# Graph network layer with edge network, count-matrix aggregation and masked attention

A Trainium2 kernel in raw Bass, and a series of changes to it. Each change is traced through the code, then its result is given.

Five instruction streams, one per engine queue, run through numbered stages; `stage_start` waits until every semaphore in `done` has reached the stage's count. GpSimd gathers node rows for the edges into four slots of `gat`, which SP stores to `a_edges`, while PE builds an edge-count matrix that goes to `c_parts` as two bf16 halves. Later stages stream blocks of 128 rows or, transposed, 128 columns of `c_parts` through the five slots of `c_ring`, with `c_loaded` counting loads and `c_used` counting the slots PE has finished. In pass 3 the Vector engine also reads the transposed blocks, writes 0 or `MASKED` into two slots of `new_mask`, and ACT stores them to `masks`, paced by `mask_made` and `mask_stored`. The attention stage reloads `masks` through a five-slot ring before its row maxima, exponentials and weighted sums.

## The inputs

The reference program's inputs, by name, type and shape:

~~~text
x: float32 [3125, 128]
src: int32 [100000]
dst: int32 [100000]
L0_gnn_W1: float32 [128, 256]
L0_gnn_b1: float32 [128]
L0_gnn_g1: float32 [128]
L0_gnn_be1: float32 [128]
L0_gnn_W2: float32 [128, 128]
L0_gnn_b2: float32 [128]
L0_gnn_g2: float32 [128]
L0_gnn_be2: float32 [128]
L1_gnn_W_fwd: float32 [128, 128]
L1_gnn_b_fwd: float32 [128]
L1_gnn_W_bwd: float32 [128, 128]
L1_gnn_b_bwd: float32 [128]
L2_gnn_Wi: float32 [128, 128]
L2_gnn_bi: float32 [128]
L2_gnn_A: float32 [128, 128]
L2_gnn_Wp: float32 [128, 130]
L3_gnn_Wq: float32 [128, 128]
L3_gnn_bq: float32 [128]
L3_gnn_Wk: float32 [128, 128]
L3_gnn_bk: float32 [128]
L3_gnn_Wv: float32 [128, 128]
L3_gnn_bv: float32 [128]
L3_gnn_Wo: float32 [128, 128]
L3_gnn_bo: float32 [128]
~~~

## The kernel

This version passes the check below. Parts that the changes do not touch are left out, as marked.

~~~python
import concourse.bass as bass
from concourse import mybir
from contextlib import ExitStack
P = 128
N = 3125
NB = -(-N // P)
NP = NB * P
E = 100000
GE = 512
NG = -(-E // GE)
EP = NG * GE
NT = EP // P
UE = 2 * GE
NU = EP // UE
PE_EDGES = 256
NPAIR = EP // PE_EDGES
WP = 98
LAST = E - (NG - 1) * GE
EPS = 1e-5
CENTER = NP // 2
CW = 400
NC = NP // CW
BANK = 512
CHUNKS = [(c, min(BANK, NP - c)) for c in range(0, NP, BANK)]
H = 8
HD = P // H
QUADS = 2
HQ = H // QUADS
HW = 32
QK_SLOTS = ((0, 0), (0, 1), (1, 0), (1, 1), (0, 2), (2, 0))
KQK = len(QK_SLOTS) * HD
MASKED = -1e30
HALVES = (slice(0, 3 * BANK), slice(3 * BANK, NP))
SC = 5
GNN_LAYERS = 4
PAIR0 = 512
VISIT0 = 64
RING = 5
def gnn(nc, ins, out):
    f32, bf16, f16, i32 = mybir.dt.float32, mybir.dt.bfloat16, mybir.dt.float16, mybir.dt.int32
    ALU = mybir.AluOpType
    ACT = mybir.ActivationFunctionType
    AX = mybir.AxisListType
    ds = bass.ds
    a_table = nc.dram_tensor("a_table", (NP, P), f32).ap()
    a_edges = nc.dram_tensor("a_edges", (NG, P, GE), f32).ap()
    r1_edges = nc.dram_tensor("r1_edges", (P, EP), f32).ap()
    c_parts = nc.dram_tensor("c_parts", (2 * NP, NP), bf16).ap()
    masks = nc.dram_tensor("masks", (NP, NP), bf16).ap()
    pair_rows = nc.dram_tensor("pair_rows", (2, WP, NPAIR // WP), i32).ap()
    unit_rows = nc.dram_tensor("unit_rows", (2, WP, NU // WP), i32).ap()
    block_rows = nc.dram_tensor("block_rows", (2, NB), i32).ap()
    qk_parts = nc.dram_tensor("qk_parts", (6, P, NP), bf16).ap()
    head_sums = nc.dram_tensor("head_sums", (QUADS, P, NP), f32).ap()
    flag_row = nc.dram_tensor("flag_row", (P, 1), f32).ap()
# ... lines 56 to 58 left out
    with ctx:
        def sem(name):
            return ctx.enter_context(nc.semaphore(name))
        at = [-(-nc.sbuf_base // 64) * 64]
        size = {f32: 4, i32: 4, bf16: 2, f16: 2}
        def sb(name, shape, dt):
            n = size[dt]
            for s in shape[1:]:
                n *= s
            t = nc.alloc_sbuf_tensor_at(name, shape, dt, offset=at[0])
            at[0] += -(-n // 64) * 64
            assert at[0] <= nc.sbuf_usable_end, (name, at[0])
            return t
# ... lines 72 to 75 left out
        W = {n: sb(n, [P, a.shape[1]], f32) for n, a in ins.items() if n[0] == "W"}
        V = {n: sb(n, [P, 1], f32) for n, a in ins.items() if n[0] == "v"}
# ... lines 78 to 109 left out
        after_b = at[0]
        at[0] = base
        c_hi = sb("c_hi", [P, NP], bf16)
        c_lo = sb("c_lo", [P, NP], bf16)
        over = sb("over", [P, NB], f32)
        over_out = sb("over_out", [P, NP], bf16)
        over1 = sb("over1", [P, 1], f32)
        overrow = sb("overrow", [1, P], f32)
        gat = sb("gat", [P, 4, GE], f32)
        gidx = sb("gidx", [P, 4, 4], i32)
        assert at[0] <= after_b - 3 * NP * 2
        at[0] = after_b
        one_src = sb("one_src", [P, 2, 2, NP], bf16)
        one_dst = sb("one_dst", [P, 2, 2, P], bf16)
        at[0] = base
        a_in = sb("a_in", [P, 2, UE], f32)
        r1 = sb("r1", [P, 2, UE], f32)
        stats = sb("stats", [P, NG, 6], f32)
        w2s = sb("w2s", [P, P], f32)
# ... lines 129 to 143 left out
        nd = sb("nd", [P, NB, 3], f32)
        weff = sb("weff", [P, P], f32)
        wtmp = sb("wtmp", [P, 4, P], f32)
        hT_start = at[0]
        hT = sb("hT", [P, NP], f32)
        assert c_ring_end <= after_b - 3 * NP * 2 and hT_start >= after_b
        dd = sb("dd", [P, NP], f32)
        dsr = sb("dsr", [P, NP], f32)
        q2 = sb("q2", [P, NP], f32)
        new_mask = sb("new_mask", [P, 2, NP], bf16)
        at[0] = base
        selh = sb("selh", [H, P], f32)
        bv_bc = sb("bv_bc", [P, P], f32)
        qp = sb("qp", [P, HQ, NP], bf16)
        kp = sb("kp", [P, HQ, NP], bf16)
        vaug = sb("vaug", [P, NB, H, HW], f32)
        attn = at[0]
        parts3 = sb("parts3", [P, 3, NP], bf16)
        parts3k = sb("parts3k", [P, 3, NP], bf16)
# ... lines 163 to 179 left out
        psum = ctx.enter_context(nc.psum_tensor("psum", [P, 8 * BANK], f32))
        def bank(j, n=BANK):
            return psum[:, j * BANK:j * BANK + n]
        done = {e: sem(f"{e}_stages") for e in ("sp", "pool", "act", "dve", "pe")}
        loaded = sem("loaded")
        step = {e: sem(f"{e}_steps") for e in ("act", "dve", "pe", "pool")}
        held = {e: sem(f"{e}_held") for e in ("act", "dve", "pe", "pool", "sp")}
        steps = dict.fromkeys(step, 0)
        passed = dict.fromkeys(done, 0)
        names = ("root_asked root_made ln_dve ln_psum ln_sq lims_ready lims_stored rows_back windows_ready "
                 "windows_stored windows_back ab_taken a_stored over1_ready over_stored over_back h1_psum bv_back "
                 "qk_parts_ready qk_stored mask_used mask_made m_rows_ready m_rows_stored full_ready sums_back out_sb "
                 "out_stored consts_ready row_sb r1_made bn2_ready agg_added agg_taken vaug_ready "
                 "pw_ready ab_ready slot_free c_made c_stored chunk_free over_ready halves_psum halves_taken "
                 "bn1_ready w2_psum agg_done agg_psum node_psum node_taken nd_psum nd_sb gcn_sum gcn_relu "
                 "weff_sum weff_abs hT_psum hT_ready asym_psum asym_taken delta_ready tanh_ready bq_ready qk_psum "
                 "qk_scaled m_rows_psum ex_ready pw_free o_stored o_ready pv_taken sc_psum h_parts x_ready "
                 "one_ready deg_psum deg_taken visit_free visit_ready w2_ready agg_ready agg_sum weff_ready "
                 "hT_next s_free s_psum m_parts_ready attn_ready attn_psum wo_psum out_psum").split()
        S = {n: sem(n) for n in names}
        gathered = [sem(f"gathered{s}") for s in range(4)]
        a_staged = [sem(f"a_staged{s}") for s in range(4)]
        gat_free = [sem(f"gat_free{s}") for s in range(4)]
        a_loaded = [sem(f"a_loaded{s}") for s in range(2)]
        dst_loaded = [sem(f"dst_loaded{s}") for s in range(2)]
        dst_used = [sem(f"dst_used{s}") for s in range(2)]
        r1_stored = [sem(f"r1_stored{s}") for s in range(2)]
        r1_loaded = [sem(f"r1_loaded{s}") for s in range(2)]
        h2_psum = {n: sem(f"h2_psum{n}") for n in (3, 4)}
        h2_taken = {n: sem(f"h2_taken{n}") for n in (3, 4)}
        packed = sem("packed")
        mask_stored = [sem(f"mask_stored{s}") for s in range(2)]
        mask_loaded = [sem(f"mask_loaded{r}") for r in range(RING)]
        raw_loaded = [sem(f"raw_loaded{r}") for r in range(2)]
        c_loaded = [sem(f"c_loaded{s}") for s in range(RING)]
        S["c_used"] = sem("c_used")
        def after(eng, s, n):
            if not (isinstance(n, int) and n <= 0):
                eng.wait_ge(s, n)
        def hold(name, eng, s, n):
            eng.wait_ge(s, n)
            eng.sem_inc(held[name], 1)
        def unit(eng, g):
            word = eng.value_load(unit_tab[0:1, 3, ds(g, 1)], min_val=0, max_val=(VISIT0 + NB * NU) * 1024)
            def number(value, least, most):
                return nc.s_assert_within(eng.snap(value), least, most)
            return (number(word & 31, 0, NB - 1), number((word >> 5) & 31, 1, NB),
                    number(word >> 10, 0, VISIT0 + NB * NU))
        def slot_again(n, slots, j, u):
            before = u - slots if u >= slots else max(w for w in range(n) if w % slots == u % slots) - n
            return j * n + (before + 1 + n)
        def stepped(name, eng, i):
            steps[name] += 1
            i.then_inc(step[name], 1)
            eng.wait_ge(step[name], steps[name])
        def stage_end(name, eng, last):
            if last is None:
                eng.sem_inc(done[name], 1)
            else:
                last.then_inc(done[name], 1)
        def stage_start(name, eng):
            passed[name] += 1
            for e in done:
                eng.wait_ge(done[e], passed[name])
        roots = dict(act=0, dve=0)
        def root_act(act, to, of, bias):
            n = roots["act"] = roots["act"] + 1
            act.wait_ge(S["root_asked"], n)
            nc.scalar.activation(to, of, ACT.Sqrt, bias=bias).then_inc(S["root_made"], 1)
        def root_dve(dve, to):
            n = roots["dve"] = roots["dve"] + 1
            dve.sem_inc(S["root_asked"], 1)
            dve.wait_ge(S["root_made"], n)
            stepped("dve", dve, nc.vector.reciprocal(to, to))
# ... lines 254 to 270 left out
        def norm_act(act):
            n = norms["act"] = norms["act"] + 1
            act.wait_ge(S["ln_dve"], 3 * n - 1)
            nc.scalar.activation(z[:, :], y[:, :], ACT.Square).then_inc(S["ln_sq"], 1)
            act.wait_ge(S["ln_psum"], 3 * n - 1)
            root_act(act, rstd[:, :], bank(7, NB), eps1[:, 0:1])
# ... lines 277 to 287 left out
        def _(sp):
            sp.dma_start(x[:, 0:N], ins["xT"]).then_inc(loaded, 16)
            for name in list(W) + list(V):
                sp.dma_start((W if name in W else V)[name][:, :], ins[name]).then_inc(loaded, 16)
            sp.dma_start(src_i[:, :], ins["src_cols"]).then_inc(loaded, 16)
            sp.dma_start(dst_i[:, :], ins["dst_cols"]).then_inc(loaded, 16)
            sp.dma_start(edge_order[:, :], ins["dst_rows"].rearrange("a (p e) -> (a p) e", p=WP)).then_inc(loaded, 16)
# ... lines 295 to 314 left out
            with sp.Fori(0, NG // 4) as i:
                for s in range(4):
                    sp.wait_ge(gathered[s], 64 * i + 64)
                    sp.dma_start(a_edges[ds(4 * i + s, 1)].rearrange("o p e -> (o p) e"),
                                 gat[:, s, :]).then_inc(a_staged[s], 16)
                    if s:
                        sp.wait_ge(a_staged[s - 1], 16 * i + 16)
                        sp.sem_inc(gat_free[s - 1], 1)
                sp.wait_ge(a_staged[3], 16 * i + 16)
                sp.sem_inc(gat_free[3], 1)
            sp.wait_ge(S["over1_ready"], 1)
            with nc.allow_non_contiguous_dma(reason="a column of 128 numbers"):
                sp.dma_start(flag_row, over1[:, :]).then_inc(S["over_stored"], 16)
            sp.wait_ge(S["over_stored"], 16)
            sp.dma_start(overrow[:, :], flag_row.rearrange("p o -> o p")).then_inc(S["over_back"], 16)
            stage_end("sp", sp, None)
            def load_counts(q, transposed, masked_too=False):
                with sp.Fori(0, steps_sp) as i:
                    for r in range(RING):
                        hold("sp", sp, S["c_used"], steps_sp * (RING * q) + i * RING + (r + 1))
                        if masked_too:
                            hold("sp", sp, S["mask_made"], i * RING + (r + 1))
                        if transposed:
                            sp.dma_start_transpose(
                                c_ring[:, r, :],
                                c_parts[ds((i // RING) * NP, NP), ds((i % RING) * (RING * P) + r * P, P)]
                            ).then_inc(c_loaded[r], 16)
                        else:
                            sp.dma_start(c_ring[:, r, :], c_parts[ds(i * (RING * P) + r * P, P), :]
                                         ).then_inc(c_loaded[r], 16)
            stage_start("sp", sp)
            steps_sp = sp.value_load(parts_tab[0:1, 0:1], min_val=RING, max_val=2 * RING)
            load_counts(0, False)
            load_counts(1, True)
            load_counts(2, False)
            stage_end("sp", sp, None)
            stage_start("sp", sp)
            def fetch(i):
                for s in range(2):
# ... lines 354 to 364 left out
            def fetch_r1(i):
                for s in range(2):
                    after(sp, h2_psum[4], 2 * i + s - 1)
                    sp.dma_start(a_in[:, s, :], r1_edges[:, ds((2 * i + s) * UE, UE)]).then_inc(r1_loaded[s], 16)
            fetch_r1(0)
            with sp.Fori(1, NU // 2) as i:
                fetch_r1(i)
            stage_end("sp", sp, None)
            stage_start("sp", sp)
            load_counts(3, True, True)
            sp.wait_ge(S["mask_made"], RING + NB)
            load_counts(4, False)
            stage_end("sp", sp, None)
            stage_start("sp", sp)
            for q in range(5, 5 + GNN_LAYERS):
                load_counts(q, True)
            stage_end("sp", sp, None)
            stage_start("sp", sp)
            sp.dma_start(bv_bc[:, :], ins["v_bv"].rearrange("p o -> o p").broadcast_to([P, P])).then_inc(S["bv_back"], 16)
            sp.wait_ge(S["qk_parts_ready"], 1)
            for m in range(3):
                sp.dma_start(qk_parts[m], parts3[:, m, :]).then_inc(S["qk_stored"], 16)
                sp.dma_start(qk_parts[3 + m], parts3k[:, m, :]).then_inc(S["qk_stored"], 16)
            sp.wait_ge(S["qk_stored"], 96)
            stage_end("sp", sp, None)
            for quad in range(QUADS):
                stage_start("sp", sp)
                with sp.Fori(0, NB // RING) as i:
                    for r in range(RING):
                        hold("sp", sp, S["mask_used"], i * RING + r + 1 + quad * NB)
                        sp.dma_start(mask[:, r, :], masks[ds(i * (RING * P) + r * P, P), :]
                                     ).then_inc(mask_loaded[r], 16)
                sp.wait_ge(S["m_rows_ready"], quad + 1)
                for hh in range(HQ):
                    sp.dma_start(kp[KQK:KQK + 3, hh, :], m_rows[3 * hh:3 * hh + 3, :]).then_inc(S["m_rows_stored"], 16)
                sp.wait_ge(S["m_rows_stored"], 16 * HQ * (quad + 1))
                stage_end("sp", sp, None)
                stage_start("sp", sp)
                with sp.Fori(0, NC) as j:
                    for w in range(NB // SC):
                        hold("sp", sp, S["full_ready"], slot_again(NB // SC, 2, j, w) + quad * NC * (NB // SC))
# ... lines 406 to 412 left out
            for h in range(H):
                quad, row = h // HQ, (h % HQ) * HW
                sp.dma_start(y[h * HD:(h + 1) * HD, :], head_sums[quad, row:row + HD, :]).then_inc(S["sums_back"], 16)
                sp.dma_start(z[h:h + 1, :], head_sums[quad, row + HD:row + HD + 1, :]).then_inc(S["sums_back"], 16)
            stage_end("sp", sp, None)
            stage_start("sp", sp)
            for b in range(NB):
                rows = min(P, N - b * P)
                sp.wait_ge(S["out_sb"], b + 1)
                sp.dma_start(out[b * P:b * P + rows, :], y[0:rows, b * P:(b + 1) * P]).then_inc(S["out_stored"], 16)
            sp.wait_ge(S["out_stored"], 16 * NB)
        @block.gpsimd
        def _(pool):
# ... lines 426 to 428 left out
            for m in (identf, identb):
                g.affine_select(out=m[:, :], in_=m[:, :], compare_op=ALU.not_equal, fill=1.0, base=0,
                                pattern=[[-1, P]], channel_multiplier=1)
            pool.wait_ge(loaded, 16 * len(ins))
            for m, sign in ((W["Wp"], 1), (W["WpT"], -1)):
                g.affine_select(out=m[:, :], in_=m[:, :], compare_op=ALU.is_ge, fill=0.0, base=-1,
# ... lines 435 to 440 left out
                   allow_small_or_imprecise_dtypes=True)
            g.iota(win[:, 0, :], pattern=[[-1, NPAIR]], base=NPAIR, channel_multiplier=0,
                   allow_small_or_imprecise_dtypes=True)
            g.iota(win[:, 1, :], pattern=[[1, NPAIR]], base=1, channel_multiplier=0,
                   allow_small_or_imprecise_dtypes=True)
            g.iota(iota[:, :], pattern=[[1, NP]], base=-CENTER, channel_multiplier=0,
                   allow_small_or_imprecise_dtypes=True).then_inc(S["consts_ready"], 1)
            stage_end("pool", pool, None)
            stage_start("pool", pool)
            def gather(i):
                for s in range(4):
                    after(pool, gat_free[s], i)
                    g.tensor_copy(gidx[:, s, :], src_i[:, ds(16 * i + 4 * s, 4)]).then_inc(S["row_sb"], 1)
                    hold("pool", pool, S["row_sb"], 4 * i + s + 1)
                    for k in range(4):
                        g.indirect_dma_start(gat[:, s, k * P:(k + 1) * P], None, a_table,
                                             bass.IndirectOffsetOnAxis(ap=gidx[:, s, k:k + 1], axis=0)
                                             ).then_inc(gathered[s], 16)
            gather(0)
            with pool.Fori(1, NG // 4) as i:
                gather(i)
            stage_end("pool", pool, None)
            for n in range(2, 7):
                stage_start("pool", pool)
                if n == 3:
                    def keep_r1(i):
                        for s in range(2):
                            hold("pool", pool, S["r1_made"], 2 * i + s + 1)
                            pool.dma_start(r1_edges[:, ds((2 * i + s) * UE, UE)], r1[:, s, :]).then_inc(r1_stored[s], 16)
                    with pool.Fori(0, NU // 2) as i:
# ... lines 471 to 473 left out
                if n == 4:
                    pool.wait_ge(S["bn2_ready"], 1)
                    pool.sem_inc(S["agg_added"], VISIT0)
                    def add_sums(i):
                        for s in range(2):
                            first, end, before = unit(pool, 2 * i + s)
                            with pool.Fori(first, end) as b:
                                hold("pool", pool, S["agg_taken"], before + b + 1)
                                hold("pool", pool, S["agg_added"], before + b)
                                g.tensor_tensor(y[:, ds(b * P, P)], y[:, ds(b * P, P)], visit_sum[:, :], ALU.add
                                                ).then_inc(S["agg_added"], 1)
                    with pool.Fori(0, NU // 2) as i:
                        add_sums(i)
# ... lines 487 to 490 left out
                                                  base=0, pattern=[[1, P]], channel_multiplier=-HD))
            stepped("pool", pool, g.affine_select(out=selh[:, :], in_=selh[:, :], compare_op=ALU.is_ge, fill=0.0,
                                                  base=HD - 1, pattern=[[-1, P]], channel_multiplier=HD))
            stepped("pool", pool, g.memset(qp[KQK:P, :, :], 1.0))
            stepped("pool", pool, g.memset(vaug[:, :, :, :], 0.0))
            g.memset(vaug[:, :, :, HD:HD + 1], 1.0).then_inc(S["vaug_ready"], 1)
            stage_end("pool", pool, None)
            for quad in range(QUADS):
                stage_start("pool", pool)
                stage_end("pool", pool, None)
                stage_start("pool", pool)
                if not quad:
                    pool.sem_inc(S["full_ready"], NB // SC)
                with pool.Fori(0, NC) as j:
                    for w in range(NB // SC):
                        uses = sum(1 for k in range(NB // SC) if k % 2 == w % 2)
                        hold("pool", pool, raw_loaded[w % 2], j * (32 * uses) + 32 * (w // 2 + 1) + quad * NC * 32 * uses)
                        hold("pool", pool, S["pw_ready"],
                             slot_again(NB // SC, 3, j, w) * (2 * SC) + quad * NC * 2 * NB)
                        g.tensor_tensor(c_full[:, w % 3, :, :], c_raw[:, w % 2, 0, :, :], c_raw[:, w % 2, 1, :, :],
                                        ALU.add).then_inc(S["full_ready"], 1)
                stage_end("pool", pool, None)
            stage_start("pool", pool)
# ... lines 514 to 516 left out
        def _(act):
# ... lines 518 to 527 left out
            with act.Fori(0, NB) as b:
# ... lines 529 to 533 left out
                act.wait_ge(S["c_made"], 8 * b + 8)
                act.dma_start(c_parts[ds(b * P, P), :], c_hi[:, :]).then_inc(S["c_stored"], 16)
                act.wait_ge(S["chunk_free"], 8 * b + 8)
                act.dma_start(c_parts[ds(b * P + NP, P), :], c_lo[:, :]).then_inc(S["c_stored"], 16)
                a.activation(over_out[:, :], c_lo[:, :], ACT.Square, accum_out=over[:, ds(b, 1)]
                             ).then_inc(S["over_ready"], 1)
# ... lines 540 to 553 left out
            def relu1(i, s):
                after(act, h2_psum[3], 2 * i + s - 1)
                after(act, r1_stored[s], 16 * i)
                act.wait_ge(S["h1_psum"], 2 * i + s + 1)
                a.activation(r1[:, s, :], psum[:, s * UE:(s + 1) * UE], ACT.Relu, scale=vec[:, 4:5],
                             bias=vec[:, 5:6]).then_inc(S["r1_made"], 1)
            relu1(0, 0)
            relu1(0, 1)
# ... lines 562 to 569 left out
            for k in range(GE // P):
                last = a.activation(row3[:, k * P:(k + 1) * P], bank(7)[0:3, 0:P], ACT.Copy)
            last.then_inc(S["bn2_ready"], 1)
            def relu2(i, s):
                after(act, S["agg_done"], 2 * i + s - 1)
                act.wait_ge(h2_psum[4], 2 * i + s + 1)
                a.activation(u[:, s, :], psum[:, s * UE:(s + 1) * UE], ACT.Relu).then_inc(h2_taken[4], 1)
            def take_sums(i, s):
                first, end, before = unit(act, 2 * i + s)
                with act.Fori(first, end) as b:
                    act.wait_ge(S["agg_added"], before + b)
                    act.wait_ge(S["agg_psum"], before + b + 2)
                    a.activation(visit_sum[:, :], bank(4, P), ACT.Copy).then_inc(S["agg_taken"], 1)
            act.sem_inc(S["agg_taken"], VISIT0)
            relu2(0, 0)
# ... lines 585 to 594 left out
            def messages(q, width, scales):
                for b in range(NB):
                    act.wait_ge(S["node_psum"], q * NB + b + 1)
                    for m, (to, factor) in enumerate(scales):
                        o = (b % 4) * BANK + m * P
                        last = a.activation(to[:, b * P:(b + 1) * P], psum[:, o:o + P], ACT.Copy,
                                            scale=nd[:, b, factor:factor + 1])
                    last.then_inc(S["node_taken"], 1)
            stage_start("act", act)
            act.wait_ge(S["nd_psum"], 1)
            a.activation(nd[:, :, :].rearrange("p b j -> p (b j)"), bank(7, 3 * NB), ACT.Copy
                         ).then_inc(S["nd_sb"], 1)
            act.wait_ge(S["nd_sb"], 1)
            messages(0, 2 * P, ((hn, 0), (hT, 1)))
            for b in range(NB):
                act.wait_ge(S["mask_made"], RING + b + 1)
                act.dma_start(masks[b * P:(b + 1) * P, :], new_mask[:, b % 2, :]).then_inc(mask_stored[b % 2], 16)
            for s in range(2):
                act.wait_ge(mask_stored[s], 16 * len(range(s, NB, 2)))
            act.wait_ge(S["gcn_sum"], 1)
            a.activation(y[:, :], y[:, :], ACT.Relu, bias=vec[:, 8:9]).then_inc(S["gcn_relu"], 1)
            norm_act(act)
            stage_end("act", act, None)
            stage_start("act", act)
            act.wait_ge(S["weff_sum"], 1)
            a.activation(wtmp[:, 0, :], weff[:, :], ACT.Abs, accum_out=vec[:, 9:10]).then_inc(S["weff_abs"], 1)
            act.wait_ge(S["hT_psum"], 1)
            a.activation(hT[:, :], psum[:, 0:NP], ACT.Relu, bias=V["v_bi"][:, 0:1]).then_inc(S["hT_ready"], 1)
# ... lines 623 to 639 left out
            for quad in range(QUADS):
# ... lines 641 to 646 left out
                act.wait_ge(S["m_rows_psum"], quad + 1)
                a.activation(m_rows[:, :], psum[0:HQ * 3, 0:NP], ACT.Copy).then_inc(S["m_rows_ready"], 1)
                stage_end("act", act, None)
                stage_start("act", act)
# ... lines 651 to 653 left out
                def sums_out(j):
                    act.wait_ge(S["pw_free"], j * pairs + (2 + quad * NC) * pairs)
                    after(act, S["o_stored"], 16 * (j + quad * NC))
                    a.activation(o_sb[:, :], bank(6, CW), ACT.Copy).then_inc(S["o_ready"], 1)
                    hold("act", act, S["o_ready"], j + 1 + quad * NC)
                    act.sem_inc(S["pv_taken"], 1)
                    act.dma_start(head_sums[quad, :, ds(j * CW, CW)], o_sb[:, :]).then_inc(S["o_stored"], 16)
# ... lines 661 to 680 left out
        def _(dve):
            v = nc.vector
            def do(i):
                stepped("dve", dve, i)
            def split_col(col):
                do(v.tensor_copy(col_b[:, 0:1], col))
                do(v.tensor_tensor(col_f[:, 4:5], col, col_b[:, 0:1], ALU.subtract))
                do(v.tensor_copy(col_b[:, 1:2], col_f[:, 4:5]))
                do(v.tensor_tensor(col_f[:, 5:6], col_f[:, 4:5], col_b[:, 1:2], ALU.subtract))
                do(v.tensor_copy(col_b[:, 2:3], col_f[:, 5:6]))
                do(v.tensor_copy(col_f[:, 0:3], col_b[:, 0:3]))
            def split(parts, whole, at=slice(0, NP)):
                do(v.tensor_copy(parts[:, 0, at], whole[:, at]))
                do(v.tensor_tensor(whole[:, at], whole[:, at], parts[:, 0, at], ALU.subtract))
                do(v.tensor_copy(parts[:, 1, at], whole[:, at]))
                do(v.tensor_tensor(whole[:, at], whole[:, at], parts[:, 1, at], ALU.subtract))
                do(v.tensor_copy(parts[:, 2, at], whole[:, at]))
            def split_messages(whole, taken):
                for i in range(NB // RING):
                    if taken is not None:
                        dve.wait_ge(S["node_taken"], taken + (i + 1) * RING)
                    split(hp, whole, slice(i * RING * P, (i + 1) * RING * P))
                    dve.sem_inc(S["h_parts"], 1)
                dve.sem_inc(S["h_parts"], NB // RING)
            dve.wait_ge(loaded, 16 * len(ins))
            do(v.memset(x[:, N:NP], 0.0))
            do(v.memset(z[:, N:NP], 0.0))
# ... lines 708 to 721 left out
            dve.wait_ge(S["rows_back"], 64)
            dve.wait_ge(S["consts_ready"], 1)
            do(v.tensor_scalar(win[:, 2, :], pair_bc[:, 0, :], nodeid[0:NB, 0:1], None, ALU.is_le))
            do(v.tensor_scalar(win[:, 3, :], pair_bc[:, 1, :], nodeid[0:NB, 0:1], None, ALU.is_ge))
# ... lines 726 to 735 left out
            def visits(tab, n, start):
                do(v.memset(rowf[:, 0, 0:n], 1.0))
                do(v.tensor_tensor(rowf[:, 1, 0:n], tab[:, 1, :], tab[:, 0, :], ALU.subtract))
                do(v.tensor_tensor_scan(rowf[:, 2, 0:n], rowf[:, 0, 0:n], rowf[:, 1, 0:n], 0.0, ALU.mult, ALU.add))
                do(v.tensor_tensor(rowf[:, 3, 0:n], rowf[:, 2, 0:n], tab[:, 1, :], ALU.subtract))
                do(v.tensor_scalar(tab[:, 2, :], rowf[:, 3, 0:n], float(start), None, ALU.add))
# ... lines 742 to 761 left out
            def window(eng, b):
                first = eng.value_load(block_tab[0:1, 0, ds(b, 1)], min_val=0, max_val=NPAIR - 2)
                end = eng.value_load(block_tab[0:1, 1, ds(b, 1)], min_val=2, max_val=NPAIR)
                before = eng.value_load(block_tab[0:1, 2, ds(b, 1)], min_val=PAIR0 - NPAIR, max_val=PAIR0 + NB * NPAIR)
                return first, end, before
            def rest_of_counts(b):
                for j in range(NC):
                    dve.wait_ge(S["c_made"], 8 * b + j + 1)
                    v.tensor_tensor(c_lo[:, j * CW:(j + 1) * CW], bank(j, CW), c_hi[:, j * CW:(j + 1) * CW],
                                    ALU.subtract).then_inc(S["chunk_free"], 1)
            def count_block(b):
                first, end, before = window(dve, b)
                one_hots(b, first, before)
                if not isinstance(b, int):
                    rest_of_counts(b + -1)
                with dve.Fori(first + 1, end) as p:
                    one_hots(b, p, before)
# ... lines 779 to 787 left out
            do(v.tensor_scalar(overrow[:, 0:1], overrow[:, 0:1], 0.0, 5.0, ALU.is_gt, ALU.mult))
            v.tensor_scalar(parts_tab[:, 0:1], overrow[:, 0:1], 5.0, None, ALU.add).then_inc(done["dve"], 1)
            def batch_norm(gain, shift, bias, to):
                root_dve(dve, vec[:, 3:4])
                do(v.tensor_tensor(vec[:, to:to + 1], vec[:, 3:4], gain, ALU.mult))
                do(v.tensor_tensor(vec[:, 2:3], vec[:, 2:3], bias, ALU.add))
                do(v.tensor_tensor(vec[:, 2:3], bias, vec[:, 2:3], ALU.subtract))
                do(v.tensor_tensor(vec[:, 2:3], vec[:, 2:3], vec[:, to:to + 1], ALU.mult))
                do(v.tensor_tensor(vec[:, to + 1:to + 2], shift, vec[:, 2:3], ALU.add))
            stage_start("dve", dve)
            def weigh(half, degrees, to):
                do(v.tensor_tensor(hT[:, :], half[:, :], degrees[:, :], ALU.mult))
                do(v.tensor_reduce(out=vec[:, to:to + 1], in_=hT[:, :], op=ALU.add, axis=AX.X))
                do(v.tensor_tensor(hT[:, :], hT[:, :], half[:, :], ALU.mult))
                do(v.tensor_reduce(out=vec[:, to + 1:to + 2], in_=hT[:, :], op=ALU.add, axis=AX.X))
# ... lines 803 to 837 left out
            dve.sem_inc(S["bn1_ready"], 1)
            def count(g, k, s, last=GE):
                dve.wait_ge(h2_psum[3], k + 1)
                for half, n in ((0, GE), (1, last)):
                    i = v.bn_stats(stats[:, ds(2 * g + half, 1), :].rearrange("p o s -> p (o s)"),
                                   bank(4 + 2 * s + half, n))
                i.then_inc(h2_taken[3], 1)
            def pass1(i):
                for s in range(2):
# ... lines 847 to 849 left out
                    with dve.Fori(first, end) as b:
                        dve.wait_ge(S["visit_free"], before + b + 1)
                        v.tensor_scalar(oht[:, ds((before + b) & 1, 1), :].rearrange("p o e -> p (o e)"),
                                        dst_bc[:, s, :], nodeid[:, ds(b, 1)], None,
                                        ALU.is_equal).then_inc(S["visit_ready"], 1)
                    after(dve, dst_used[s], i)
                    v.memset(vec[:, 30 + s:31 + s], 0.0).then_inc(dst_used[s], 1)
# ... lines 857 to 886 left out
            with dve.Fori(1, NU // 2) as i:
                pass2(i)
            first, end, before = unit(dve, NU - 1)
            dve.wait_ge(S["agg_added"], before + end)
            do(v.tensor_tensor(y[:, :], y[:, :], x[:, :], ALU.add))
            norm_dve(dve)
            stage_start("dve", dve)
            do(v.tensor_tensor(vec[:, 8:9], V["v_bf"][:, 0:1], V["v_bb"][:, 0:1], ALU.add))
            split_messages(hn, 0)
            dve.sem_inc(S["mask_made"], RING)
            steps_dve = dve.value_load(parts_tab[0:1, 0:1], min_val=RING, max_val=2 * RING)
            for b in range(NB):
                dve.wait_ge(c_loaded[b % RING], steps_dve * (16 * 3) + (b // RING + 1) * 16)
                after(dve, mask_stored[b % 2], 16 * (b // 2))
                v.tensor_scalar(new_mask[:, b % 2, :], c_ring[:, b % RING, :], 0.0, MASKED, ALU.is_equal,
                                ALU.mult).then_inc(S["mask_made"], 1)
            for s in range(2):
                dve.wait_ge(mask_stored[s], 16 * len(range(s, NB, 2)))
            dve.sem_inc(S["mask_made"], NB)
            dve.wait_ge(S["agg_sum"], 1)
            do(v.tensor_tensor(y[:, :], psum[:, 0:NP], dd[:, :], ALU.mult))
            split_messages(hT, None)
            dve.wait_ge(S["agg_sum"], 2)
            do(v.tensor_tensor(z[:, :], psum[:, 0:NP], dsr[:, :], ALU.mult))
            do(v.tensor_tensor(y[:, :], y[:, :], z[:, :], ALU.add))
            dve.sem_inc(S["gcn_sum"], 1)
            dve.wait_ge(S["gcn_relu"], 1)
            do(v.tensor_tensor(y[:, :], y[:, :], x[:, :], ALU.add))
# ... lines 915 to 946 left out
            dve.wait_ge(S["bv_back"], 16)
            dve.wait_ge(S["vaug_ready"], 1)
            for b in range(NB):
                dve.wait_ge(S["node_psum"], (1 + GNN_LAYERS) * NB + b + 1)
# ... lines 951 to 954 left out
            stage_end("dve", dve, None)
            for quad in range(QUADS):
                stage_start("dve", dve)
                if not quad:
                    dve.sem_inc(S["mask_used"], RING)
                    dve.sem_inc(S["s_free"], 2)
                halves = 2 * HQ
                with dve.Fori(0, NB // RING) as i:
                    for r in range(RING):
                        hold("dve", dve, mask_loaded[r], 16 * i + 16 + quad * (16 * NB // RING))
                        for n in range(halves):
                            o = (n % 2) * 4 * BANK
                            hold("dve", dve, S["s_free"], i * (RING * halves) + r * halves + n + 1 + quad * NB * halves)
                            hold("dve", dve, S["s_psum"], i * (RING * halves) + r * halves + n + 1 + quad * NB * halves)
                            v.tensor_tensor_reduce(
                                out=masked[:, n % 2, :].rearrange("p (c t) -> p c t", c=4),
                                in0=psum[:, o:o + 4 * BANK].rearrange("p (c t) -> p c t", c=4)[:, :, 0:CW],
                                in1=mask[:, r, (n % 2) * 4 * CW:(n % 2 + 1) * 4 * CW].rearrange("p (c t) -> p c t", c=4),
                                scale=1.0, scalar=-3e38, op0=ALU.add, op1=ALU.max,
                                accum_out=mx[:, n:n + 1]).then_inc(S["s_free"], 1)
                        hold("dve", dve, S["s_free"], i * (RING * halves) + (r + 1) * halves + 2 + quad * NB * halves)
                        v.tensor_reduce(out=mxs[:, ds(i * RING + r, 1), :].rearrange("p o h -> p (o h)"),
                                        in_=mx[:, :].rearrange("p (h c) -> p h c", c=2), op=ALU.max,
                                        axis=AX.X).then_inc(S["mask_used"], 1)
                        hold("dve", dve, S["mask_used"], i * RING + r + 1 + RING + quad * NB)
                do(v.tensor_scalar(mtmp[:, :, :], mxs[:, :, :], MASKED / 2, -1.0, ALU.is_gt, ALU.mult))
# ... lines 981 to 992 left out
                with dve.Fori(0, NC) as j:
                    for n in range(pairs):
                        w = (n // 2) // SC
                        if n % (2 * SC) == 0:
                            dve.wait_ge(S["full_ready"], j * (NB // SC) + w + 1 + (quad * NC + 1) * (NB // SC))
                        dve.wait_ge(S["ex_ready"], j * pairs + n + 1 + (quad * NC + 1) * pairs)
                        dve.wait_ge(S["pw_free"], slot_again(pairs, 4, j, n) + quad * NC * pairs)
# ... lines 1000 to 1006 left out
            stage_start("dve", dve)
            dve.wait_ge(S["sums_back"], 16 * 2 * H)
            do(v.tensor_scalar(z[0:H, :], z[0:H, :], 0.5, None, ALU.max))
            do(v.reciprocal(z[0:H, :], z[0:H, :]))
# ... lines 1011 to 1018 left out
            for b in range(NB):
                dve.wait_ge(S["out_psum"], b + 1)
                v.tensor_copy(y[:, b * P:(b + 1) * P], bank(b % 4, P)).then_inc(S["out_sb"], 1)
        @block.tensor
        def _(pe):
            t = nc.tensor
            pe.wait_ge(loaded, 16 * len(ins))
            pe.wait_ge(S["x_ready"], 1)
            for b in range(NB):
                after(pe, S["ab_taken"], b - 3)
                o = (b % 4) * BANK
                t.matmul(psum[:, o:o + 2 * P], z[:, b * P:(b + 1) * P], W["W1"][:, :],
                         start=True, stop=True).then_inc(S["ab_ready"], 1)
            pe.wait_ge(S["consts_ready"], 1)
            stage_end("pe", pe, None)
            stage_start("pe", pe)
            pe.sem_inc(S["slot_free"], 2 * PAIR0 + 4)
            def window_pe(b):
                first = pe.value_load(block_tab[0:1, 0, ds(b, 1)], min_val=0, max_val=NPAIR - 2)
                end = pe.value_load(block_tab[0:1, 1, ds(b, 1)], min_val=2, max_val=NPAIR)
                before = pe.value_load(block_tab[0:1, 2, ds(b, 1)], min_val=PAIR0 - NPAIR, max_val=PAIR0 + NB * NPAIR)
                return first, end, before
            def count_tile(slot, s, j, start):
                return t.matmul(bank(j, CW), one_dst[:, ds(slot, 1), s, :].rearrange("p o n -> p (o n)"),
                                one_src[:, ds(slot, 1), s, j * CW:(j + 1) * CW].rearrange("p o n -> p (o n)"),
                                start=start, stop=True, skip_group_check=True)
# ... lines 1045 to 1065 left out
            def aggregate(q, parts, messages=None):
                def chunk(i):
                    if messages is not None:
                        pe.wait_ge(S["h_parts"], i + (1 + messages * (2 * NB // RING)))
                    for r in range(RING):
                        pe.wait_ge(c_loaded[r], steps_pe * (16 * q) + (i * 16 + 16))
                        first = r * P if isinstance(i, int) else (i % RING) * (RING * P) + r * P
                        new = isinstance(i, int) and r == 0
                        for m in range(len(parts)):
                            weights = parts[m][:, ds(first, P)] if len(parts) > 1 else parts[m]
                            for c, w in CHUNKS:
                                last = t.matmul(psum[:, c:c + w], weights, c_ring[:, r, c:c + w],
                                                start=new and m == 0, stop=True, skip_group_check=not (new and m == 0))
                        last.then_inc(S["c_used"], 1)
                chunk(0)
                with pe.Fori(1, steps_pe) as i:
                    chunk(i)
            def node_rows(q, features, weights, width, halves=None):
                for b in range(NB):
# ... lines 1085 to 1089 left out
                    t.matmul(psum[:, o:o + width], features[:, b * P:(b + 1) * P], weights[:, 0:width],
                             start=True, stop=True).then_inc(S["node_psum"], 1)
            def feature_rows(weights, features, ready):
                for c, w in CHUNKS:
                    last = t.matmul(psum[:, c:c + w], weights[:, :], features[:, c:c + w], start=True, stop=True)
                last.then_inc(ready, 1)
# ... lines 1096 to 1130 left out
            def layer2(i, s):
                pe.wait_ge(S["r1_made"], 2 * i + s + 1)
                after(pe, h2_taken[3], 2 * i + s - 1)
                for half in range(2):
                    last = t.matmul(bank(4 + 2 * s + half), W["W2T"][:, :], r1[:, s, half * GE:(half + 1) * GE],
                                    start=True, stop=True)
                last.then_inc(h2_psum[3], 1)
# ... lines 1138 to 1286 left out
_INS = ["x", "src", "dst", "L0_gnn_W1", "L0_gnn_b1", "L0_gnn_g1", "L0_gnn_be1", "L0_gnn_W2", "L0_gnn_b2", "L0_gnn_g2",
# ... lines 1288 to 1290 left out
def kernel(**inputs):
# ... lines 1292 to 1296 left out
    def edges(e):
        padded = _np.full((EP,), NP - 1, e.dtype)
        padded[:E] = e
        return padded
# ... lines 1301 to 1330 left out
    for name, array in laid.items():
        array = _np.ascontiguousarray(array)
        arrays[f"in_{name}"] = array
        ins[name] = nc.dram_tensor(f"in_{name}", array.shape, _mybir.dt.from_np(array.dtype), kind="ExternalInput").ap()
    out = nc.dram_tensor("out_x", (N, P), _mybir.dt.float32, kind="ExternalOutput").ap()
# ... lines 1336 to 1339 left out
~~~

## The check

Each version is built for the chip and then run in the instruction-level simulator with its race detector on. The run must end, and the outputs must be finite and agree with the reference within bounds. A version can fail by a data race (a PSUM bank conflict among them), a semaphore race, a deadlock, NaN or inf, wrong values, a read of memory that it has not written, or a refusal by the build. The simulator fills memory that was never written with NaN and refuses most reads of bytes that still belong to an earlier tile.

## Change 1, to the kernel above

~~~diff
--- before.py
+++ after.py
@@ -447,18 +447,13 @@
                    allow_small_or_imprecise_dtypes=True).then_inc(S["consts_ready"], 1)
             stage_end("pool", pool, None)
             stage_start("pool", pool)
-            def gather(i):
-                for s in range(4):
-                    after(pool, gat_free[s], i)
-                    g.tensor_copy(gidx[:, s, :], src_i[:, ds(16 * i + 4 * s, 4)]).then_inc(S["row_sb"], 1)
-                    hold("pool", pool, S["row_sb"], 4 * i + s + 1)
-                    for k in range(4):
-                        g.indirect_dma_start(gat[:, s, k * P:(k + 1) * P], None, a_table,
-                                             bass.IndirectOffsetOnAxis(ap=gidx[:, s, k:k + 1], axis=0)
-                                             ).then_inc(gathered[s], 16)
-            gather(0)
-            with pool.Fori(1, NG // 4) as i:
-                gather(i)
+            for n in range(NG):
+                after(pool, gat_free[n % 4], n // 4)
+                for k in range(GE // P):
+                    tile = n * (GE // P) + k
+                    g.indirect_dma_start(gat[:, n % 4, k * P:(k + 1) * P], None, a_table,
+                                         bass.IndirectOffsetOnAxis(ap=src_i[:, tile:tile + 1], axis=0)
+                                         ).then_inc(gathered[n % 4], 16)
             stage_end("pool", pool, None)
             for n in range(2, 7):
                 stage_start("pool", pool)
~~~

The change unrolls the gather loop over `NG` in Python and passes columns of `src_i` directly as gather offsets, without the copy into `gidx`. Two things are to be checked: whether `src_i[:, tile:tile + 1]` holds the indices that `gidx` held, intact until each gather has read them, and whether `gat_free[n % 4]` at `n // 4` proves that the slot's previous store has finished.

Column `k` of `gidx[:, s, :]` was a copy of column `16 * i + 4 * s + k` of `src_i`. With n = 4i + s and `GE // P` equal to 4, `tile = n * (GE // P) + k` is the same column, from 0 to 783. `pool.wait_ge(loaded, 16 * len(ins))` stands in the stage before. The old loop read columns 780 to 783 in its last trip, so `src_i` was live through the whole loop already. SP waits for `gathered[s]` up to 64 * 49 = 3136, every gather of the slot, before its `stage_end`, and each later `stage_start` waits for `done["sp"]`. The indices outlive their reads.

SP adds one to `gat_free[s]` only after `a_staged[s]` has reached `16 * i + 16`, the full count of that trip's store. So `gat_free[n % 4]` at `n // 4` means that all `n // 4` earlier stores of the slot are finished. For n below 4 the count is 0, `after` emits nothing, and the slot is fresh. Refills are held back this way, so 64 counts on `gathered` belong to one trip of four gathers.

Verdict: it passes the check.

Result: the version passed the check.

## Change 2, on top of change 1

~~~diff
--- before.py
+++ after.py
@@ -116,7 +116,6 @@
         over1 = sb("over1", [P, 1], f32)
         overrow = sb("overrow", [1, P], f32)
         gat = sb("gat", [P, 4, GE], f32)
-        gidx = sb("gidx", [P, 4, 4], i32)
         assert at[0] <= after_b - 3 * NP * 2
         at[0] = after_b
         one_src = sb("one_src", [P, 2, 2, NP], bf16)
@@ -150,7 +149,6 @@
         dd = sb("dd", [P, NP], f32)
         dsr = sb("dsr", [P, NP], f32)
         q2 = sb("q2", [P, NP], f32)
-        new_mask = sb("new_mask", [P, 2, NP], bf16)
         at[0] = base
         selh = sb("selh", [H, P], f32)
         bv_bc = sb("bv_bc", [P, P], f32)
@@ -188,8 +186,8 @@
         passed = dict.fromkeys(done, 0)
         names = ("root_asked root_made ln_dve ln_psum ln_sq lims_ready lims_stored rows_back windows_ready "
                  "windows_stored windows_back ab_taken a_stored over1_ready over_stored over_back h1_psum bv_back "
-                 "qk_parts_ready qk_stored mask_used mask_made m_rows_ready m_rows_stored full_ready sums_back out_sb "
-                 "out_stored consts_ready row_sb r1_made bn2_ready agg_added agg_taken vaug_ready "
+                 "qk_parts_ready qk_stored mask_used m_rows_ready m_rows_stored full_ready sums_back out_sb "
+                 "out_stored consts_ready row_sb r1_made bn2_ready agg_added agg_taken vaug_ready mask_ready "
                  "pw_ready ab_ready slot_free c_made c_stored chunk_free over_ready halves_psum halves_taken "
                  "bn1_ready w2_psum agg_done agg_psum node_psum node_taken nd_psum nd_sb gcn_sum gcn_relu "
                  "weff_sum weff_abs hT_psum hT_ready asym_psum asym_taken delta_ready tanh_ready bq_ready qk_psum "
@@ -208,7 +206,6 @@
         h2_psum = {n: sem(f"h2_psum{n}") for n in (3, 4)}
         h2_taken = {n: sem(f"h2_taken{n}") for n in (3, 4)}
         packed = sem("packed")
-        mask_stored = [sem(f"mask_stored{s}") for s in range(2)]
         mask_loaded = [sem(f"mask_loaded{r}") for r in range(RING)]
         raw_loaded = [sem(f"raw_loaded{r}") for r in range(2)]
         c_loaded = [sem(f"c_loaded{s}") for s in range(RING)]
@@ -328,12 +325,10 @@
             sp.wait_ge(S["over_stored"], 16)
             sp.dma_start(overrow[:, :], flag_row.rearrange("p o -> o p")).then_inc(S["over_back"], 16)
             stage_end("sp", sp, None)
-            def load_counts(q, transposed, masked_too=False):
+            def load_counts(q, transposed):
                 with sp.Fori(0, steps_sp) as i:
                     for r in range(RING):
                         hold("sp", sp, S["c_used"], steps_sp * (RING * q) + i * RING + (r + 1))
-                        if masked_too:
-                            hold("sp", sp, S["mask_made"], i * RING + (r + 1))
                         if transposed:
                             sp.dma_start_transpose(
                                 c_ring[:, r, :],
@@ -371,8 +366,7 @@
                 fetch_r1(i)
             stage_end("sp", sp, None)
             stage_start("sp", sp)
-            load_counts(3, True, True)
-            sp.wait_ge(S["mask_made"], RING + NB)
+            load_counts(3, True)
             load_counts(4, False)
             stage_end("sp", sp, None)
             stage_start("sp", sp)
@@ -392,8 +386,8 @@
                 with sp.Fori(0, NB // RING) as i:
                     for r in range(RING):
                         hold("sp", sp, S["mask_used"], i * RING + r + 1 + quad * NB)
-                        sp.dma_start(mask[:, r, :], masks[ds(i * (RING * P) + r * P, P), :]
-                                     ).then_inc(mask_loaded[r], 16)
+                        sp.dma_start_transpose(mask[:, r, :], c_parts[0:NP, ds(i * (RING * P) + r * P, P)]
+                                               ).then_inc(mask_loaded[r], 16)
                 sp.wait_ge(S["m_rows_ready"], quad + 1)
                 for hh in range(HQ):
                     sp.dma_start(kp[KQK:KQK + 3, hh, :], m_rows[3 * hh:3 * hh + 3, :]).then_inc(S["m_rows_stored"], 16)
@@ -492,6 +486,11 @@
             stage_end("pool", pool, None)
             for quad in range(QUADS):
                 stage_start("pool", pool)
+                with pool.Fori(0, NB // RING) as i:
+                    for r in range(RING):
+                        hold("pool", pool, mask_loaded[r], 16 * i + 16 + quad * (16 * NB // RING))
+                        g.tensor_scalar(mask[:, r, :], mask[:, r, :], 0.0, MASKED, ALU.is_equal,
+                                        ALU.mult).then_inc(S["mask_ready"], 1)
                 stage_end("pool", pool, None)
                 stage_start("pool", pool)
                 if not quad:
@@ -601,11 +600,6 @@
                          ).then_inc(S["nd_sb"], 1)
             act.wait_ge(S["nd_sb"], 1)
             messages(0, 2 * P, ((hn, 0), (hT, 1)))
-            for b in range(NB):
-                act.wait_ge(S["mask_made"], RING + b + 1)
-                act.dma_start(masks[b * P:(b + 1) * P, :], new_mask[:, b % 2, :]).then_inc(mask_stored[b % 2], 16)
-            for s in range(2):
-                act.wait_ge(mask_stored[s], 16 * len(range(s, NB, 2)))
             act.wait_ge(S["gcn_sum"], 1)
             a.activation(y[:, :], y[:, :], ACT.Relu, bias=vec[:, 8:9]).then_inc(S["gcn_relu"], 1)
             norm_act(act)
@@ -888,16 +882,6 @@
             stage_start("dve", dve)
             do(v.tensor_tensor(vec[:, 8:9], V["v_bf"][:, 0:1], V["v_bb"][:, 0:1], ALU.add))
             split_messages(hn, 0)
-            dve.sem_inc(S["mask_made"], RING)
-            steps_dve = dve.value_load(parts_tab[0:1, 0:1], min_val=RING, max_val=2 * RING)
-            for b in range(NB):
-                dve.wait_ge(c_loaded[b % RING], steps_dve * (16 * 3) + (b // RING + 1) * 16)
-                after(dve, mask_stored[b % 2], 16 * (b // 2))
-                v.tensor_scalar(new_mask[:, b % 2, :], c_ring[:, b % RING, :], 0.0, MASKED, ALU.is_equal,
-                                ALU.mult).then_inc(S["mask_made"], 1)
-            for s in range(2):
-                dve.wait_ge(mask_stored[s], 16 * len(range(s, NB, 2)))
-            dve.sem_inc(S["mask_made"], NB)
             dve.wait_ge(S["agg_sum"], 1)
             do(v.tensor_tensor(y[:, :], psum[:, 0:NP], dd[:, :], ALU.mult))
             split_messages(hT, None)
@@ -956,7 +940,7 @@
                 halves = 2 * HQ
                 with dve.Fori(0, NB // RING) as i:
                     for r in range(RING):
-                        hold("dve", dve, mask_loaded[r], 16 * i + 16 + quad * (16 * NB // RING))
+                        hold("dve", dve, S["mask_ready"], i * RING + r + 1 + quad * NB)
                         for n in range(halves):
                             o = (n % 2) * 4 * BANK
                             hold("dve", dve, S["s_free"], i * (RING * halves) + r * halves + n + 1 + quad * NB * halves)
~~~

The change drops `gidx`, `new_mask` and the stores to `masks`; SP now loads `mask` by transpose from `c_parts`, and GpSimd masks it in place. Two things are to be checked: whether `mask_loaded`, `mask_ready` and `mask_used` order each slot's load, masking, read and reload, and whether the transposed slice of `c_parts` yields the rows that `masks` held.

The Vector engine starts `mask_used` at `RING` = 5 and adds one per block, on the `v.tensor_reduce` held behind the slot's eight reads. SP's hold for `i * RING + r + 1 + quad * NB` thus proves that the slot's previous block was read. Each load adds 16 to `mask_loaded[r]`, five loads or 80 per quad, so GpSimd's wait for `16 * i + 16` plus 80 per quad is that load's full count. GpSimd masks the slot in place and adds one to `mask_ready`; its cores take instructions in order, so count `i * RING + r + 1 + quad * NB` covers that block. The Vector engine reads after it, and the reload stands behind that read.

In pass 3 the first five steps put columns `(i % RING) * (RING * P) + r * P` of the first NP rows of `c_parts`, transposed, into block 5i + r, whose mask went to rows 128(5i + r) of `masks`. The new transpose takes the same rows and columns, and the same `is_equal` and `mult` by `MASKED` follow. `load_counts` for q = 5 to 8 reads `c_parts` two stages before the first quad, and no printed line writes it after ACT has stored the counts, so its contents are still in place.

Verdict: it passes the check.

Result: the version passed the check.

## Change 3, to the kernel above

~~~diff
--- before.py
+++ after.py
@@ -332,8 +332,6 @@
                 with sp.Fori(0, steps_sp) as i:
                     for r in range(RING):
                         hold("sp", sp, S["c_used"], steps_sp * (RING * q) + i * RING + (r + 1))
-                        if masked_too:
-                            hold("sp", sp, S["mask_made"], i * RING + (r + 1))
                         if transposed:
                             sp.dma_start_transpose(
                                 c_ring[:, r, :],
~~~

The change removes the hold on `mask_made` from the loop in `load_counts`, so that `masked_too` no longer has any effect. Two things are to be checked: whether the Vector engine has finished reading `c_ring[:, r, :]` for `new_mask` before SP reloads that slot, and whether its wait on `c_loaded[b % RING]` still means that the slot holds block `b`.

In pass 3 two engines read each slot of `c_ring`. PE uses it for the aggregation and adds to `c_used` on its `last` matmul. The Vector engine reads it for `new_mask` and adds to `mask_made`. With the credit of `RING` = 5, the removed hold asked for 6 + r at i = 1, which means that block r had been masked. The remaining hold, on `c_used`, counts PE alone. `sp.wait_ge(S["mask_made"], RING + NB)` comes after the loop and guards only `load_counts(4, False)`.

The Vector engine's wait for block 0 is `c_loaded[0]` at `steps_dve * (16 * 3)` plus 16. That is a lower bound: the load of step 1 adds 16 more and the wait is still met. The order is then open. SP loads block 0, PE finishes slot 0 and raises `c_used`, and SP issues the transpose of block 5 into slot 0. Nothing places the Vector engine's read of block 0 before that write. The read meets a slot under rewrite, or one that already holds block 5: a data race on `c_ring`.

Verdict: it fails with a data race.

Result: the version failed with a data race.

~~~text
RaceCondition: Single-core race (core 0)
READ(c_ring_131) without proper synchronization with prior op WRITE(c_ring_131) that updates c_loaded0 to 272, but this READ only waited on c_loaded0 >= 256. The prior op is SDMA packets on HWDGE queue of SP (qSPDynamicHW) engines 0,1,2,3,4,5,6,7,8,9,10,11,12,13,14,15 (#615 on engine 0).
Prior Instruction I-621 :  SP DmaTransposeAnt out=[dt.bfloat16@c_ring_131_set:[[16000, 128], [1, 3200]]] in=[dt.bfloat16@c_parts_set:R[SP_tmp_619][[3200, 3200], [1, 128]]] tile_src_rows=16 tile_src_cols=128  update:S[c_loaded0]+=16
[cut]
~~~

## Change 4, to the kernel above

~~~diff
--- before.py
+++ after.py
@@ -607,7 +607,7 @@
             act.wait_ge(S["nd_sb"], 1)
             messages(0, 2 * P, ((hn, 0), (hT, 1)))
             for b in range(NB):
-                act.wait_ge(S["mask_made"], RING + b + 1)
+                act.wait_ge(S["mask_made"], b + 1)
                 act.dma_start(masks[b * P:(b + 1) * P, :], new_mask[:, b % 2, :]).then_inc(mask_stored[b % 2], 16)
             for s in range(2):
                 act.wait_ge(mask_stored[s], 16 * len(range(s, NB, 2)))
~~~

The change lowers the count of `mask_made` that the Scalar engine awaits before storing block `b` of `new_mask` from `RING + b + 1` to `b + 1`. Two things are to be checked: whether that count proves that block `b` is written in `new_mask[:, b % 2, :]`, and whether `mask_stored[b % 2]` still proves that a slot's store of the right block is finished before its reuse.

`dve.sem_inc(S["mask_made"], RING)` puts five counts on the semaphore before any block is made, and each `v.tensor_scalar` into `new_mask` then adds one. Block b is written at count `RING + b + 1`; count `b + 1` covers only blocks through b - 5. For b = 0 to 4 the waits for 1 to 5 are met by the credit alone.

SP's first transposed load of this pass also holds for `mask_made` at 1, so that same credit releases it, and the Vector engine's first block waits on `c_loaded[0]` for that load. ACT is already past `messages`, since `split_messages(hn, 0)` waited for `node_taken` at 25 before the credit. ACT therefore issues the store of `new_mask[:, 0, :]` at the credit, while the block still needs a whole load and a Vector pass. It reads a slot that has never been written.

`mask_stored[b % 2]` still rises by 16 per store, but it now counts stores that ran ahead of their blocks, so it no longer protects the right block. That second fault needs b = 2, after the unwritten read at b = 0.

Verdict: it reads memory that it has not written, or goes out of bounds.

Result: the version read memory that it had not written, or went out of bounds.

~~~text
RuntimeError: Attempt to read data for sbuf tensor new_mask_141 (id: 98) accessed memory that's uninitialized
~~~
